# Semaphore thresholds of the MoE tile preparation, and the first trip of the scalar engine's projection loop in the spilling graph-attention layer

A Trainium2 kernel in raw Bass, reviewed for correctness before it was run.

## The reference

~~~python
import numpy as np
import jax
import jax.numpy as jnp
def _softmax(x, axis=-1):
    return jax.nn.softmax(x, axis=axis)
def _gelu(x):
    return jax.nn.gelu(x, approximate=True)
def _silu(x):
    return jax.nn.silu(x)
def _sigmoid(x):
    return jax.nn.sigmoid(x)
def _layernorm(x, axis=-1, eps=1e-05):
    m = jnp.mean(x, axis=axis, keepdims=True)
    v = jnp.var(x, axis=axis, keepdims=True)
    return (x - m) / jnp.sqrt(v + eps)
def _scatter_add(tgt, idx, src, axis=0):
    return tgt.at[idx].add(src)
def _segment_sum(src, seg, n):
    return jax.ops.segment_sum(src, seg, n)
kernel_name = 'mk_gnn_ffn_d2_gnn_r8_c04f3a'
def setup_inputs(seed: int=0):
    np.random.seed(seed)
    _w = jnp.asarray
    def _rec_inputs():
        import jax
        import jax.numpy as jnp
        _gk = jax.random.key(seed)
        x = -0.000364 + 1 * jax.random.normal(jax.random.fold_in(_gk, 1), (1250, 768), jnp.float32)
        src = jax.random.randint(jax.random.fold_in(_gk, 2), (20000,), 0, 1250, jnp.int32)
        dst = jax.random.randint(jax.random.fold_in(_gk, 3), (20000,), 0, 1250, jnp.int32)
        _o = jnp.argsort(dst, stable=True)
        src = src[_o]
        dst = dst[_o]
        return (x, src, dst)
    x, src, dst = _rec_inputs()
    def _L0_gnn_setup():
        import jax, jax.numpy as jnp
        import numpy as np
        N_NODES = 2500
        N_EDGES = 12500
        D_IN = 768
        NEG_SLOPE = 0.2
        def _gat_layer(x, W, attn_l, attn_r, bias, src, dst, num_heads, head_dim, use_elu):
            N = x.shape[0]
            z = (x @ W).reshape(N, num_heads, head_dim)
            el = jnp.sum(z * attn_l, axis=-1)
            er = jnp.sum(z * attn_r, axis=-1)
            e = jax.nn.leaky_relu(el[src] + er[dst], NEG_SLOPE)
            m = jax.ops.segment_max(e, dst, num_segments=N)
            ex = jnp.exp(e - m[dst])
            denom = jax.ops.segment_sum(ex, dst, num_segments=N)
            alpha = ex / denom[dst]
            msg = alpha[:, :, None] * z[src]
            out = jax.ops.segment_sum(msg, dst, num_segments=N)
            out = out + z
            out = out + bias.reshape(1, num_heads, head_dim)
            if use_elu:
                out = jax.nn.elu(out)
            return out.reshape(N, num_heads * head_dim)
        key = jax.random.key(seed)
        ks = jax.random.split(key, 16)
        node_features = jax.random.normal(ks[0], (N_NODES, D_IN), dtype=jnp.float32)
        src = jax.random.randint(ks[1], (N_EDGES,), 0, N_NODES)
        dst = jax.random.randint(ks[2], (N_EDGES,), 0, N_NODES)
        s = 1.0 / np.sqrt(D_IN)
        inp = {'node_features': node_features, 'src': src, 'dst': dst}
        heads = [(12, 64), (12, 64), (1, 768)]
        for i, (H, D) in enumerate(heads):
            inp[f'W{i}'] = jax.random.normal(ks[3 + 4 * i], (D_IN, H * D), dtype=jnp.float32) * s
            inp[f'al{i}'] = jax.random.normal(ks[4 + 4 * i], (H, D), dtype=jnp.float32) * s
            inp[f'ar{i}'] = jax.random.normal(ks[5 + 4 * i], (H, D), dtype=jnp.float32) * s
            inp[f'b{i}'] = jnp.zeros((H * D,), dtype=jnp.float32)
        return inp
    _L0_gnn_all = _L0_gnn_setup()
    _L0_gnn_in = {k: v for k, v in _L0_gnn_all.items() if k in ('W0', 'al0', 'ar0', 'b0', 'W1', 'al1', 'ar1', 'b1', 'W2', 'al2', 'ar2', 'b2')}
    del _L0_gnn_all
    def _L0_ffn_setup():
        import jax, jax.numpy as jnp
        import numpy as np
        DECAY = 0.9
        EPS = 0.01
        TOP_K = 2
        key = jax.random.key(seed)
        k1, k2, k3, k4 = jax.random.split(key, 4)
        B, S, H, I, E = (4, 256, 768, 256, 8)
        return {'hidden_states': jax.random.normal(k1, (B, S, H), jnp.float32), 'router_w': jax.random.normal(k2, (E, H), jnp.float32) * 0.02, 'w1': jax.random.normal(k3, (E, I, H), jnp.float32) * 0.02, 'w2': jax.random.normal(k4, (E, H, I), jnp.float32) * 0.02}
    _L0_ffn_all = _L0_ffn_setup()
    _L0_ffn_in = {k: v for k, v in _L0_ffn_all.items() if k in ('router_w', 'w1', 'w2')}
    del _L0_ffn_all
    def _L1_gnn_setup():
        import jax, jax.numpy as jnp
        import numpy as np
        N_NODES = 1250
        N_EDGES = 10000
        IN_DIM, HID, OUT_DIM, HEADS = (768, 512, 768, 4)
        NEG_SLOPE = 0.2
        def _gat_layer(x, src, dst, W, a_src, a_dst, b, heads, d_out, concat):
            N = x.shape[0]
            h = (x @ W).reshape(N, heads, d_out)
            as_n = jnp.einsum('nhd,hd->nh', h, a_src)
            ad_n = jnp.einsum('nhd,hd->nh', h, a_dst)
            e = jax.nn.leaky_relu(as_n[src] + ad_n[dst], NEG_SLOPE)
            e_max = jax.lax.stop_gradient(jax.ops.segment_max(e, dst, num_segments=N))
            ex = jnp.exp(e - e_max[dst])
            denom = jax.ops.segment_sum(ex, dst, num_segments=N)
            alpha = ex / (denom[dst] + 1e-16)
            msg = alpha[:, :, None] * h[src]
            out = jax.ops.segment_sum(msg, dst, num_segments=N)
            out = out.reshape(N, heads * d_out) if concat else out.mean(axis=1)
            return out + b
        key = jax.random.key(seed)
        ks = jax.random.split(key, 10)
        g = 0.05
        return {'x': jax.random.normal(ks[0], (N_NODES, IN_DIM), jnp.float32), 'edge_index': jax.random.randint(ks[1], (2, N_EDGES), 0, N_NODES, jnp.int64), 'W1': jax.random.normal(ks[2], (IN_DIM, HEADS * HID), jnp.float32) * g, 'a1_src': jax.random.normal(ks[3], (HEADS, HID), jnp.float32) * g, 'a1_dst': jax.random.normal(ks[4], (HEADS, HID), jnp.float32) * g, 'b1': jnp.zeros((HEADS * HID,), jnp.float32), 'W2': jax.random.normal(ks[5], (HEADS * HID, OUT_DIM), jnp.float32) * g, 'a2_src': jax.random.normal(ks[6], (1, OUT_DIM), jnp.float32) * g, 'a2_dst': jax.random.normal(ks[7], (1, OUT_DIM), jnp.float32) * g, 'b2': jnp.zeros((OUT_DIM,), jnp.float32)}
    _L1_gnn_all = _L1_gnn_setup()
    _L1_gnn_in = {k: v for k, v in _L1_gnn_all.items() if k in ('W1', 'a1_src', 'a1_dst', 'b1', 'W2', 'a2_src', 'a2_dst', 'b2')}
    del _L1_gnn_all
    def _L1_ffn_setup():
        import jax, jax.numpy as jnp
        import numpy as np
        TOP_K = 2
        key = jax.random.key(seed)
        ks = jax.random.split(key, 5)
        B, T, C, H, E = (4, 1024, 768, 384, 8)
        x = jax.random.normal(ks[0], (B, T, C), dtype=jnp.float32)
        Wg = jax.random.normal(ks[1], (C, E), dtype=jnp.float32) * 0.02
        W1 = jax.random.normal(ks[2], (E, C, H), dtype=jnp.float32) * (1.0 / np.sqrt(C))
        b1 = jnp.zeros((E, H), dtype=jnp.float32)
        W2 = jax.random.normal(ks[3], (E, H, C), dtype=jnp.float32) * (1.0 / np.sqrt(H))
        b2 = jnp.zeros((E, C), dtype=jnp.float32)
        return {'x': x, 'Wg': Wg, 'W1': W1, 'b1': b1, 'W2': W2, 'b2': b2}
    _L1_ffn_all = _L1_ffn_setup()
    _L1_ffn_in = {k: v for k, v in _L1_ffn_all.items() if k in ('Wg', 'W1', 'b1', 'W2', 'b2')}
    del _L1_ffn_all
    return {'x': x, 'src': src, 'dst': dst, 'L0_gnn_W0': _L0_gnn_in['W0'], 'L0_gnn_al0': _L0_gnn_in['al0'], 'L0_gnn_ar0': _L0_gnn_in['ar0'], 'L0_gnn_b0': _L0_gnn_in['b0'], 'L0_gnn_W1': _L0_gnn_in['W1'], 'L0_gnn_al1': _L0_gnn_in['al1'], 'L0_gnn_ar1': _L0_gnn_in['ar1'], 'L0_gnn_b1': _L0_gnn_in['b1'], 'L0_gnn_W2': _L0_gnn_in['W2'], 'L0_gnn_al2': _L0_gnn_in['al2'], 'L0_gnn_ar2': _L0_gnn_in['ar2'], 'L0_gnn_b2': _L0_gnn_in['b2'], 'L0_ffn_router_w': _L0_ffn_in['router_w'], 'L0_ffn_w1': _L0_ffn_in['w1'], 'L0_ffn_w2': _L0_ffn_in['w2'], 'L1_gnn_W1': _L1_gnn_in['W1'], 'L1_gnn_a1_src': _L1_gnn_in['a1_src'], 'L1_gnn_a1_dst': _L1_gnn_in['a1_dst'], 'L1_gnn_b1': _L1_gnn_in['b1'], 'L1_gnn_W2': _L1_gnn_in['W2'], 'L1_gnn_a2_src': _L1_gnn_in['a2_src'], 'L1_gnn_a2_dst': _L1_gnn_in['a2_dst'], 'L1_gnn_b2': _L1_gnn_in['b2'], 'L1_ffn_Wg': _L1_ffn_in['Wg'], 'L1_ffn_W1': _L1_ffn_in['W1'], 'L1_ffn_b1': _L1_ffn_in['b1'], 'L1_ffn_W2': _L1_ffn_in['W2'], 'L1_ffn_b2': _L1_ffn_in['b2']}
def reference(x, src, dst, L0_gnn_W0, L0_gnn_al0, L0_gnn_ar0, L0_gnn_b0, L0_gnn_W1, L0_gnn_al1, L0_gnn_ar1, L0_gnn_b1, L0_gnn_W2, L0_gnn_al2, L0_gnn_ar2, L0_gnn_b2, L0_ffn_router_w, L0_ffn_w1, L0_ffn_w2, L1_gnn_W1, L1_gnn_a1_src, L1_gnn_a1_dst, L1_gnn_b1, L1_gnn_W2, L1_gnn_a2_src, L1_gnn_a2_dst, L1_gnn_b2, L1_ffn_Wg, L1_ffn_W1, L1_ffn_b1, L1_ffn_W2, L1_ffn_b2):
    import jax
    import jax.numpy as jnp
    def _L0_gnn_ref(node_features, W0, al0, ar0, b0, W1, al1, ar1, b1, W2, al2, ar2, b2, src, dst):
        import jax, jax.numpy as jnp
        import numpy as np
        N_NODES = 2500
        N_EDGES = 12500
        D_IN = 768
        NEG_SLOPE = 0.2
        def _gat_layer(x, W, attn_l, attn_r, bias, src, dst, num_heads, head_dim, use_elu):
            N = x.shape[0]
            z = (x @ W).reshape(N, num_heads, head_dim)
            el = jnp.sum(z * attn_l, axis=-1)
            er = jnp.sum(z * attn_r, axis=-1)
            e = jax.nn.leaky_relu(el[src] + er[dst], NEG_SLOPE)
            m = jax.ops.segment_max(e, dst, num_segments=N)
            ex = jnp.exp(e - m[dst])
            denom = jax.ops.segment_sum(ex, dst, num_segments=N)
            alpha = ex / denom[dst]
            msg = alpha[:, :, None] * z[src]
            out = jax.ops.segment_sum(msg, dst, num_segments=N)
            out = out + z
            out = out + bias.reshape(1, num_heads, head_dim)
            if use_elu:
                out = jax.nn.elu(out)
            return out.reshape(N, num_heads * head_dim)
        x = _gat_layer(node_features, W0, al0, ar0, b0, src, dst, 12, 64, True)
        x = _gat_layer(x, W1, al1, ar1, b1, src, dst, 12, 64, True)
        x = _gat_layer(x, W2, al2, ar2, b2, src, dst, 1, 768, False)
        return x
    def _L0_ffn_ref(hidden_states, router_w, w1, w2):
        import jax, jax.numpy as jnp
        import numpy as np
        DECAY = 0.9
        EPS = 0.01
        TOP_K = 2
        B, S, H = hidden_states.shape
        E = router_w.shape[0]
        flat = hidden_states.reshape(B * S, H)
        logits = flat @ router_w.T
        probs = jax.nn.softmax(logits, axis=-1)
        topk_probs, topk_idx = jax.lax.top_k(probs, TOP_K)
        importance = jax.lax.stop_gradient(probs).sum(axis=0)
        running = jnp.ones((E,), dtype=flat.dtype)
        blended = running + (1.0 - DECAY) * (importance - running)
        running = blended + EPS
        balance = running[topk_idx]
        balanced = topk_probs / balance
        balanced = balanced / balanced.sum(axis=-1, keepdims=True)
        h = jnp.einsum('th,eih->tei', flat, w1)
        h = jax.nn.silu(h)
        outs = jnp.einsum('tei,ehi->teh', h, w2)
        sel = jnp.take_along_axis(outs, topk_idx[:, :, None], axis=1)
        combined = (sel * balanced[..., None]).sum(axis=1)
        return combined.reshape(B, S, H)
    def _L1_gnn_ref(x, edge_index, W1, a1_src, a1_dst, b1, W2, a2_src, a2_dst, b2):
        import jax, jax.numpy as jnp
        import numpy as np
        N_NODES = 1250
        N_EDGES = 10000
        IN_DIM, HID, OUT_DIM, HEADS = (768, 512, 768, 4)
        NEG_SLOPE = 0.2
        def _gat_layer(x, src, dst, W, a_src, a_dst, b, heads, d_out, concat):
            N = x.shape[0]
            h = (x @ W).reshape(N, heads, d_out)
            as_n = jnp.einsum('nhd,hd->nh', h, a_src)
            ad_n = jnp.einsum('nhd,hd->nh', h, a_dst)
            e = jax.nn.leaky_relu(as_n[src] + ad_n[dst], NEG_SLOPE)
            e_max = jax.lax.stop_gradient(jax.ops.segment_max(e, dst, num_segments=N))
            ex = jnp.exp(e - e_max[dst])
            denom = jax.ops.segment_sum(ex, dst, num_segments=N)
            alpha = ex / (denom[dst] + 1e-16)
            msg = alpha[:, :, None] * h[src]
            out = jax.ops.segment_sum(msg, dst, num_segments=N)
            out = out.reshape(N, heads * d_out) if concat else out.mean(axis=1)
            return out + b
        N = x.shape[0]
        loops = jnp.arange(N, dtype=edge_index.dtype)
        src = jnp.concatenate([edge_index[0], loops])
        dst = jnp.concatenate([edge_index[1], loops])
        h = _gat_layer(x, src, dst, W1, a1_src, a1_dst, b1, HEADS, HID, True)
        h = jax.nn.elu(h)
        out = _gat_layer(h, src, dst, W2, a2_src, a2_dst, b2, 1, OUT_DIM, False)
        return out
    def _L1_ffn_ref(x, Wg, W1, b1, W2, b2):
        import jax, jax.numpy as jnp
        import numpy as np
        TOP_K = 2
        E = Wg.shape[-1]
        logits = jnp.einsum('btc,ce->bte', x, Wg)
        probs = jax.nn.softmax(logits, axis=-1)
        top_vals, top_idx = jax.lax.top_k(probs, TOP_K)
        gates = (jax.nn.one_hot(top_idx, E, dtype=probs.dtype) * top_vals[..., None]).sum(-2)
        h = jax.nn.relu(jnp.einsum('btc,ech->bteh', x, W1) + b1)
        y = jnp.einsum('bteh,ehc->btec', h, W2) + b2
        out = jnp.einsum('bte,btec->btc', gates, y)
        return out
    edge_index = jnp.stack([src, dst])
    x = x + _L0_gnn_ref(_layernorm(x, axis=-1), L0_gnn_W0, L0_gnn_al0, L0_gnn_ar0, L0_gnn_b0, L0_gnn_W1, L0_gnn_al1, L0_gnn_ar1, L0_gnn_b1, L0_gnn_W2, L0_gnn_al2, L0_gnn_ar2, L0_gnn_b2, src, dst)
    x = x + _L0_ffn_ref(_layernorm(x, axis=-1)[None], L0_ffn_router_w, L0_ffn_w1, L0_ffn_w2)[0]
    x = x + _L1_gnn_ref(_layernorm(x, axis=-1), edge_index, L1_gnn_W1, L1_gnn_a1_src, L1_gnn_a1_dst, L1_gnn_b1, L1_gnn_W2, L1_gnn_a2_src, L1_gnn_a2_dst, L1_gnn_b2)
    x = x + _L1_ffn_ref(_layernorm(x, axis=-1)[None], L1_ffn_Wg, L1_ffn_W1, L1_ffn_b1, L1_ffn_W2, L1_ffn_b2)[0]
    return x
_drawn_inputs = setup_inputs
def setup_inputs(seed=0):
    import zlib
    import numpy as np
    out = dict(_drawn_inputs(seed))
    spreads = {'L0_gnn_b0': (0.0, 0.1),
     'L0_gnn_b1': (0.0, 0.1),
     'L0_gnn_b2': (0.0, 0.1),
     'L1_gnn_b1': (0.0, 0.1),
     'L1_gnn_b2': (0.0, 0.1),
     'L1_ffn_b1': (0.0, 0.717),
     'L1_ffn_b2': (0.0, 0.535)}
    factors = {'L0_gnn_ar0': 14.381, 'L0_gnn_ar1': 20.237, 'L1_gnn_a2_dst': 8.0}
    for name, (base, spread) in spreads.items():
        noise = np.random.default_rng([zlib.crc32(name.encode()), seed]).standard_normal(out[name].shape)
        drawn = base * np.exp(spread * noise) if base else spread * noise
        out[name] = jnp.asarray(drawn.astype(out[name].dtype))
    for name, factor in factors.items():
        out[name] = (out[name] * factor).astype(out[name].dtype)
    return out
~~~

## The kernel before

This version passed the check below.

Parts that the change does not touch are left out, as marked.

~~~python
from contextlib import ExitStack
from types import SimpleNamespace
import numpy as np
import concourse.bass as bass
from concourse import mybir
F32 = mybir.dt.float32
BF16 = mybir.dt.bfloat16
I16 = mybir.dt.int16
I32 = mybir.dt.int32
ALU = mybir.AluOpType
ACT = mybir.ActivationFunctionType
AX = mybir.AxisListType
N = 1250
P = 125
T = N // P
HALF = N // 2
HT = T // 2
E = 20000
EP = 125
PAIRS = E // (2 * EP)
C = 768
CK = C // 128
EX = 8
NONE = -1.0e30
TINY = 1.0e-30
EPS = 1e-5
RING = 5
SLOPE = 0.2
DECAY_STEP = 1.0 - 0.9
BAL_EPS = 0.01
def split(total, parts):
    out, at = [], 0
    for n in range(parts):
        w = -(-(total - at) // (parts - n))
        w += w % 2 if at + w < total else 0
        out.append((at, w))
        at += w
# ... lines 38 to 52 left out
class Gat:
    def __init__(self, name, heads, width, k_tiles, prep, spill, add_z, signals, before):
        self.name, self.H, self.D, self.KT = name, heads, width, k_tiles
        self.F = heads * width
        self.K = k_tiles * 128
        self.prep, self.spill, self.add_z = prep, spill, add_z
        self.batched = width == 64
        self.groups = [(g, min(4, k_tiles - g)) for g in range(0, k_tiles, 4)]
        if spill:
            self.chunks = [(h * width, width) for h in range(heads)] + [(self.F, 2 * heads)]
            self.ring = len(self.chunks)
        else:
            self.chunks = [(0, self.F // 2), (self.F // 2, self.F // 2 + 2 * heads)]
            self.ring = 4
        self.cols = [(0, width + 1)] if self.batched else [(0, width // 2), (width // 2, width // 2 + 1)]
        bias = prep == "elu"
        self.loads = 64 if bias else 48
        G, NC, of = len(self.groups), len(self.chunks), [(heads + 1) // 2, heads // 2]
        banks = 2 * heads if self.batched else T * heads
        self.totals = SimpleNamespace(
            w_in=self.loads, x_in=[16 * HT] * 2, x_free=T, half_prep=T, mid=T, prepped=T, tp_ready=G * T, xt_ready=G * T,
            zp_ready=NC * T, z_ready=NC * T, ones=1, spilled=[16 * HT * spill] * 2, elt_ready=3, elt_sb=3, el_out=16,
            elb_in=[16 * n for n in of], r_ready=heads, rt_ready=heads, rt_sb=heads, r_out=[16 * n for n in of],
            rb_in=[16 * n for n in of], z_in=[16 * n * spill for n in of], e_ready=2 * T * heads, e_free=2 * T * heads,
            p_ready=2 * T * heads, p_free=2 * heads, ag_ready=banks, out_done=banks, stored=[8 * banks] * 2)
        self.since = SimpleNamespace(**{k: [0, 0] if isinstance(v, list) else 0 for k, v in vars(self.totals).items()})
        if before is not None:
            for k in vars(self.totals):
                had, more = vars(before.since)[k], vars(before.totals)[k]
                vars(self.since)[k] = [x + y for x, y in zip(had, more)] if isinstance(had, list) else had + more
        for k, s in signals.items():
            vars(self)[k] = s
class Moe:
    def __init__(self, name, inner, balanced, bias, sem):
        self.name, self.I, self.IC, self.balanced, self.bias = name, inner, inner // 128, balanced, bias
        s = lambda what, n=1: sem(f"{name}_{what}") if n == 1 else [sem(f"{name}_{what}{i}") for i in range(n)]
        self.c_in = s("c_in")
        self.x_in = s("x_in", 2)
# ... lines 91 to 94 left out
        self.tp_ready = s("tp_ready")
        self.xt_ready = s("xt_ready")
        self.lg_ready = s("lg_ready")
        self.exp_in = s("exp_in")
# ... lines 99 to 112 left out
def graph_transformer(nc, A, out):
    ctx = ExitStack()
    with ctx:
        sems = []
        def sem(name):
            s = ctx.enter_context(nc.semaphore(name))
            sems.append(s)
            return s
        def sb(name, shape, dt=F32):
            return ctx.enter_context(nc.sbuf_tensor(name, shape, dt))
        AT = sb("edge_counts", [P, T, N], I16)
        MB = sb("no_edge_bias", [P, T, N], BF16)
# ... lines 125 to 129 left out
        ARENA = 38400
# ... lines 131 to 134 left out
        P_AT, P_W = 0, 12500
        Z_AT, Z_W = P_AT + P_W, 10260
        S_AT = Z_AT + Z_W
        Ph = [carve(P_AT + h * T * HALF, P, T * HALF).rearrange("p (s d) -> p s d", s=T) for h in range(2)]
        banks = [ctx.enter_context(nc.psum_tensor(f"bank{i}", [128, 512], F32)) for i in range(8)]
        def dram(name, shape, dt=F32):
            return nc.dram_tensor(name, shape, dt, kind="Internal").ap()
# ... lines 142 to 148 left out
        signals = dict(
# ... lines 150 to 155 left out
            tp_ready=sem("tp_ready"),
            xt_ready=sem("xt_ready"),
            zp_ready=sem("zp_ready"),
            z_ready=sem("z_ready"),
# ... lines 160 to 186 left out
        ]:
            layers.append(Gat(*args, signals, layers[-1] if layers else None))
        moes = [Moe("m0", 256, True, False, sem), Moe("m1", 384, False, True, sem)]
        for n, L in enumerate(layers):
# ... lines 191 to 198 left out
            WW = L.F + 2 * L.H
# ... lines 200 to 226 left out
            if L.batched:
                L.z = carve(Z_AT, P, T * L.H * 65).rearrange("p (t h f) -> p t h f", t=T, h=L.H)
                L.z_ones = L.z[:, :, :, 64:65]
            elif L.spill:
                L.zh = [carve(Z_AT + u * T * 513, P, T * 513).rearrange("p (t f) -> p t f", t=T) for u in range(2)]
                L.stage = [carve(Z_AT + u * L.F, P, L.F).rearrange("p (h f) -> p h f", h=L.H) for u in range(2)]
            else:
                L.z = carve(Z_AT, P, T * (C + 1)).rearrange("p (t f) -> p t f", t=T)
                L.z_ones = L.z[:, :, C:C + 1]
# ... lines 236 to 306 left out
        def gat_sync(e, L):
            e.dma_start(L.w_sb[:, :, 0:L.F], L.W.rearrange("(k p) f -> p k f", p=128)).then_inc(L.w_in, 16)
            e.dma_start(L.alb[0], over(L.al.rearrange("h d -> (h d)"), 128)).then_inc(L.w_in, 16)
            e.dma_start(L.alb[1], over(L.ar.rearrange("h d -> (h d)"), 128)).then_inc(L.w_in, 16)
            if L.src_bias is not None:
                e.dma_start(L.xbias, over(L.src_bias)).then_inc(L.w_in, 16)
            with e.Fori(0, HT) as i:
                for u in range(2):
                    t = 2 * i + u
# ... lines 316 to 328 left out
            def load_z(h, u):
                e.dma_start(L.zh[u][:, :, 0:L.D], by_tile(z_heads[h, :, :])).then_inc(L.z_in[u], 16)
            if L.spill:
                for u in range(2):
                    e.wait_ge(L.spilled[u], L.since.spilled[u] + 16 * HT)
# ... lines 334 to 338 left out
            load_el(1, 1)
            if L.spill:
                e.wait_ge(L.ones, L.since.ones + 1)
                load_z(0, 0)
                load_z(1, 1)
            move_r(0, 0, 0)
            move_r(1, 1, 0)
            with e.Fori(1, L.H // 2) as i:
                for u in range(2):
                    h = 2 * i + u
                    e.wait_ge(L.r_ready, L.since.r_ready + h - 1)
                    load_el(h, u)
                    if L.spill:
                        e.wait_ge(L.p_free, L.since.p_free + 2 * h)
                        load_z(h, u)
# ... lines 354 to 356 left out
        def moe_sync(e, M):
# ... lines 358 to 360 left out
            if M.bias:
                e.dma_start(M.b1, A["L1_b1"]).then_inc(M.c_in, 16)
                e.dma_start(M.b2, A["L1_ffn_b2"]).then_inc(M.c_in, 16)
            with e.Fori(0, HT) as i:
                for u in range(2):
                    t = 2 * i + u
# ... lines 367 to 373 left out
            load_w(1, 1)
            with e.Fori(1, EX // 2) as i:
                for u in range(2):
                    e.wait_ge(M.y_ready, T * (2 * i + u - 1))
                    load_w(2 * i + u, u)
            with e.Fori(0, T) as t:
                e.wait_ge(M.y_done, 2 + T * (EX - 1) + t + 1)
                e.dma_start(by_tile(M.dst)[:, t, :], M.acc[:, t, :]).then_inc(M.stored, 16)
# ... lines 382 to 398 left out
        def gat_gpsimd(e, L):
            if L.spill:
                with e.Fori(0, HT) as i:
                    for u in range(2):
                        t = 2 * i + u
# ... lines 404 to 418 left out
            if L.H == 1:
                store(0)
            else:
                with e.Fori(0, L.H) as h:
                    store(h)
        def moe_gpsimd(e, M):
            e.sem_inc(M.raw_free, 2)
            e.sem_inc(M.y_done, 2)
        @block.gpsimd
        def _(e):
            for u in range(2):
                e.sem_inc(gs[f"oh{u}"], PAIRS)
                e.sem_inc(gs[f"used{u}"], PAIRS + 1)
            L = layers[0]
            e.sem_inc(L.x_free, 2)
            e.sem_inc(L.e_free, 2)
            e.sem_inc(L.p_free, 2)
            e.sem_inc(L.out_done, 2)
            for M in moes:
                moe_gpsimd(e, M)
            for L in layers:
                gat_gpsimd(e, L)
        def graph_tensor(e):
# ... lines 442 to 454 left out
            for b in range(T):
# ... lines 456 to 461 left out
                for c, (_, w) in enumerate(cuts):
                    e.matmul(acc[c], zero[:, 0:P], zero[:, P:P + w], start=True, stop=False)
                with e.Fori(lo, hi) as j:
                    for u in range(2):
                        e.wait_ge(gs[f"oh{u}"], before + j + 1)
# ... lines 467 to 485 left out
        def two_ahead(e, body):
            with e.Fori(0, HT - 1) as i:
                for u in range(2):
                    body(2 * i + u, u, False)
            for t in (T - 2, T - 1):
                body(t, t % 2, True)
        def gat_tensor(e, L):
            G, NC = len(L.groups), len(L.chunks)
            def transposes(t, u):
                e.wait_ge(L.prepped, L.since.prepped + t + 1)
                for g, (k0, n) in enumerate(L.groups):
                    e.wait_ge(L.xt_ready, L.since.xt_ready + G * t + g + 1)
                    for k in range(n):
                        ins = e.transpose(banks[g % 2][:, k * P:(k + 1) * P],
                                          L.xin[u][:, (k0 + k) * 128:(k0 + k + 1) * 128], ident[0:P, 0:P])
                    ins.then_inc(L.tp_ready, 1)
            def project(t, u):
                e.wait_ge(L.xt_ready, L.since.xt_ready + 2 + G * (t + 1))
                for c, (at, w) in enumerate(L.chunks):
                    bank = banks[2 + (u * NC + c) % L.ring]
                    e.wait_ge(L.z_ready, L.since.z_ready + RING - L.ring + NC * t + c + 1)
                    for k in range(L.KT):
                        ins = e.matmul(bank[0:P, 0:w], L.xt[u][:, k, :], L.w_sb[:, k, at:at + w],
                                       start=(k == 0), stop=(k == L.KT - 1))
                        if c == 0 and k == 0:
                            ins.then_inc(L.x_free, 1)
                    ins.then_inc(L.zp_ready, 1)
            e.wait_ge(L.w_in, L.since.w_in + L.loads)
            transposes(0, 0)
            def both(t, u, last):
                if not (last and u == 1):
                    transposes(t + 1, 1 - u)
                project(t, u)
# ... lines 519 to 525 left out
                    ins = e.transpose(banks[g % 2][0:L.H, (t % 4) * P:(t % 4 + 1) * P], L.elr[:, t, 0:L.H], ident[0:P, 0:P])
                ins.then_inc(L.elt_ready, 1)
            def turn_r(h, u):
                e.wait_ge(L.r_ready, L.since.r_ready + h + 1)
                if not isinstance(h, int) or h > 0:
                    e.wait_ge(L.rt_sb, L.since.rt_sb + h)
                e.transpose(banks[0][0:2 * T, 0:P], small[0:P, 64 + u * 2 * T:64 + (u + 1) * 2 * T], ident[0:P, 0:P]).then_inc(L.rt_ready, 1)
            def aggregate(h, u, i):
                if L.spill:
                    e.wait_ge(L.z_in[u], L.since.z_in[u] + 16 * (i + 1))
                for half in range(2):
                    for d in range(HT):
                        j = half * HT + d
                        if not L.batched:
                            e.wait_ge(L.out_done, L.since.out_done + T * h + j + 1)
                        elif d == 0:
                            e.wait_ge(L.out_done, L.since.out_done + 2 * h + half + 1)
                        for c, (at, w) in enumerate(L.cols):
                            bank = banks[2 + half] if L.batched else banks[2 + 2 * (j % 2) + c]
                            o = bank[0:P, d * 65:(d + 1) * 65] if L.batched else bank[0:P, 0:w]
                            for s in range(T):
                                if d == 0 and c == 0:
                                    e.wait_ge(L.p_ready, L.since.p_ready + 2 * T * h + half * T + s + 1)
                                zz = L.z[:, s, h, :] if L.batched else (L.zh[u] if L.spill else L.z)[:, s, at:at + w]
                                ins = e.matmul(o, Ph[half][:, s, d * P:(d + 1) * P], zz, start=(s == 0), stop=(s == T - 1))
                        if not L.batched or d == HT - 1:
                            ins.then_inc(L.ag_ready, 1)
                    e.matmul(banks[6][0:1, 0:1], ident[:, 0:1], ident[:, 0:1], start=True, stop=True).then_inc(L.p_free, 1)
            turn_r(0, 0)
            if L.H == 1:
                aggregate(0, 0, 0)
                return
            with e.Fori(0, L.H // 2 - 1) as i:
                turn_r(2 * i + 1, 1)
                aggregate(2 * i, 0, i)
                turn_r(2 * i + 2, 0)
                aggregate(2 * i + 1, 1, i)
            turn_r(L.H - 1, 1)
            aggregate(L.H - 2, 0, L.H // 2 - 1)
            aggregate(L.H - 1, 1, L.H // 2 - 1)
        TOK = split(N, 3)
        def moe_tensor(e, M):
            e.wait_ge(M.c_in, 80 if M.bias else 48)
            def transposes(t, u, _):
                e.wait_ge(M.prepped, t + 1)
                for g in range(2):
                    e.wait_ge(M.xt_ready, 2 * t + g + 1)
                    for k in range(4 * g, min(CK, 4 * g + 4)):
                        ins = e.transpose(banks[g][:, (k % 4) * P:(k % 4 + 1) * P],
                                          M.xn[u][:, k * 128:(k + 1) * 128], ident[0:P, 0:P])
                    ins.then_inc(M.tp_ready, 1)
            two_ahead(e, transposes)
            for t in range(T):
                e.wait_ge(M.xt_ready, 2 + 2 * (t + 1))
                for k in range(CK):
                    ins = e.matmul(banks[2][0:P, t * EX:(t + 1) * EX], M.xt[:, k, t * P:(t + 1) * P], M.wr[:, k, :],
                                   start=(k == 0), stop=(k == CK - 1))
            ins.then_inc(M.lg_ready, 1)
            def hidden(x, u, i):
                e.wait_ge(M.w_in[u], 32 * (i + 1))
                for ci in range(M.IC):
                    for n, (at, w) in enumerate(TOK):
                        j = ci * 3 + n
                        e.wait_ge(M.h_sb, 3 * M.IC * x + j + 1)
                        bank = banks[(u * 3 * M.IC + j) % 2]
                        for k in range(CK):
                            ins = e.matmul(bank[:, 0:w], M.w1s[u][:, k, ci * 128:(ci + 1) * 128], M.xt[:, k, at:at + w],
                                           start=(k == 0), stop=(k == CK - 1))
                        ins.then_inc(M.h_ready, 1)
            def outputs(x, u):
                e.wait_ge(M.h_sb, 2 + 3 * M.IC * (x + 1))
                for t in range(T):
                    y = t % 2
                    e.wait_ge(M.y_done, T * x + t + 1)
                    for c in range(2):
                        for ci in range(M.IC):
                            ins = e.matmul(banks[2 + 2 * y + c][0:P, 0:C // 2], M.ht[u][:, ci, t * P:(t + 1) * P],
                                           M.w2s[u][:, ci, c * (C // 2):(c + 1) * (C // 2)],
                                           start=(ci == 0), stop=(ci == M.IC - 1))
                    ins.then_inc(M.y_ready, 1)
            if M.balanced:
                e.wait_ge(M.probs, 1)
                e.matmul(banks[3][0:P, 0:T * EX], M.onesq, M.gflat[1], start=True, stop=True).then_inc(M.imp_ready, 1)
            if M.bias:
                e.wait_ge(M.gates, 1)
                for t in range(T):
                    if t >= 2:
                        e.wait_ge(M.gt_sb, t - 1)
                    e.transpose(banks[t % 2][0:EX, 0:P], M.g[6][:, t, :], ident[0:P, 0:P]).then_inc(M.gt_ready, 1)
                    e.wait_ge(M.gt_sb, t + 1)
                    if t >= 2:
                        e.wait_ge(M.gb_free, t - 1)
                    for c in range(2):
                        ins = e.matmul(banks[4 + 2 * (t % 2) + c][0:P, 0:C // 2], M.gt[t % 2], M.b2[:, c * (C // 2):(c + 1) * (C // 2)],
                                       start=True, stop=True)
                    ins.then_inc(M.gb_ready, 1)
                e.wait_ge(M.gb_free, T)
            e.wait_ge(M.gates, 1)
            hidden(0, 0, 0)
            with e.Fori(0, EX // 2 - 1) as i:
                hidden(2 * i + 1, 1, i)
                outputs(2 * i, 0)
# ... lines 628 to 635 left out
            for n in range(3):
                gat_tensor(e, layers[n])
            moe_tensor(e, moes[0])
            for n in range(3, 5):
                gat_tensor(e, layers[n])
            moe_tensor(e, moes[1])
        def graph_scalar(e):
            e.wait_ge(gs["et_ready"], 1)
            e.activation(e_t.rearrange("p w a j -> p (w a j)"), banks[7][0:EP, 0:4 * PAIRS], ACT.Copy).then_inc(gs["et_sb"], 1)
            def turned(b):
                for g in range(3):
                    e.wait_ge(gs["at_ready"], 3 * b + g + 1)
                    n = min(4, T - 4 * g)
                    e.activation(AT[:, 4 * g:4 * g + n, b * P:(b + 1) * P],
                                 banks[6 + (3 * b + g) % 2][0:P, 0:n * P].rearrange("p (s d) -> p s d", s=n),
                                 ACT.Copy).then_inc(gs["at_sb"], 1)
            for b in range(T):
                e.wait_ge(gs["blk_ready"], b + 1)
                if b >= 2:
                    e.wait_ge(gs["bias"], b - 1)
                for c, (at, w) in enumerate(cuts):
                    ins = e.activation(a_blk[b % 2][:, at:at + w], banks[3 * (b % 2) + c][0:P, 0:w], ACT.Copy)
                ins.then_inc(gs["blk_sb"], 1)
                if b >= 1:
                    turned(b - 1)
            turned(T - 1)
        def gat_scalar(e, L):
            G, NC = len(L.groups), len(L.chunks)
            if L is layers[0]:
                e.sem_inc(L.xt_ready, 2)
                e.sem_inc(L.z_ready, RING)
            def mid(t, u):
                e.wait_ge(L.half_prep, L.since.half_prep + t + 1)
                if L.prep == "ln":
                    e.activation(small[0:P, 16 + 4 * u + 1:16 + 4 * u + 2], small[0:P, 16 + 4 * u:16 + 4 * u + 1], ACT.Sqrt).then_inc(L.mid, 1)
                else:
                    e.activation(L.low[u], L.low[u], ACT.Exp).then_inc(L.mid, 1)
            def turned(t, u):
                for g, (k0, n) in enumerate(L.groups):
                    e.wait_ge(L.tp_ready, L.since.tp_ready + G * t + g + 1)
                    e.activation(L.xt[u][:, k0:k0 + n, :], banks[g % 2][:, 0:n * P].rearrange("p (k n) -> p k n", k=n),
                                 ACT.Copy).then_inc(L.xt_ready, 1)
            def keep(t, u, i):
                for c, (at, w) in enumerate(L.chunks):
                    bank = banks[2 + (u * NC + c) % L.ring]
                    e.wait_ge(L.zp_ready, L.since.zp_ready + NC * t + c + 1)
                    if L.spill and c == 0:
                        e.wait_ge(L.spilled[u], L.since.spilled[u] + 16 * i)
                    apart(e)
                    zw = min(w, L.F - at)
                    if zw > 0:
                        if L.batched:
                            o = L.z[:, t, at // 64:(at + zw) // 64, 0:64]
                            s = bank[0:P, 0:zw].rearrange("p (h f) -> p h f", f=64)
                        elif L.spill:
                            o, s = L.stage[u][:, c, :], bank[0:P, 0:zw]
                        else:
                            o, s = L.z[:, t, at:at + zw], bank[0:P, 0:zw]
                        ins = e.activation(o, s, ACT.Copy)
                    if w > max(zw, 0):
                        ins = e.activation(L.elr[:, t, :], bank[0:P, max(zw, 0):w], ACT.Copy)
                    ins.then_inc(L.z_ready, 1)
            mid(0, 0)
            mid(1, 1)
            turned(0, 0)
            with e.Fori(0, HT - 1) as i:
                for u in range(2):
                    t = 2 * i + u
                    turned(t + 1, 1 - u)
                    mid(t + 2, u)
                    keep(t, u, i)
            turned(T - 1, 1)
            keep(T - 2, 0, HT - 1)
            keep(T - 1, 1, HT - 1)
            for g in range(3):
                n = min(4, T - 4 * g)
                e.wait_ge(L.elt_ready, L.since.elt_ready + g + 1)
                e.activation(L.elt[0:L.H, 4 * g * P:(4 * g + n) * P], banks[g % 2][0:L.H, 0:n * P], ACT.Copy).then_inc(L.elt_sb, 1)
            e.wait_ge(L.el_out, L.since.el_out + 16)
            def rows(h, u):
                e.wait_ge(L.rt_ready, L.since.rt_ready + h + 1)
                e.activation(L.rt[u], banks[0][0:2 * T, 0:P], ACT.Copy).then_inc(L.rt_sb, 1)
            def exps(h, u, i, js):
                for j in js:
                    half, s = j // T, j % T
                    if j == 0:
                        e.wait_ge(L.rb_in[u], L.since.rb_in[u] + 16 * (i + 1))
                    e.wait_ge(L.e_free, L.since.e_free + 2 * T * h + j + 1)
                    apart(e)
                    cols = slice(half * HALF, (half + 1) * HALF)
                    e.activation(L.e[j % 2][0], L.rb[u][:, 0, cols], ACT.Exp, bias=L.elr[:, s, bass.ds(h, 1)])
                    e.activation(L.e[j % 2][1], L.rb[u][:, 1, cols], ACT.Exp, bias=L.el2[:, s, bass.ds(h, 1)]).then_inc(L.e_ready, 1)
            rows(0, 0)
            if L.H == 1:
                exps(0, 0, 0, range(2 * T))
                return
            with e.Fori(0, L.H // 2 - 1) as i:
                for u in range(2):
                    h = 2 * i + u
                    exps(h, u, i, range(ROWS_AT))
                    rows(h + 1, 1 - u)
                    exps(h, u, i, range(ROWS_AT, 2 * T))
            i = L.H // 2 - 1
            exps(L.H - 2, 0, i, range(ROWS_AT))
            rows(L.H - 1, 1)
            exps(L.H - 2, 0, i, range(ROWS_AT, 2 * T))
            exps(L.H - 1, 1, i, range(2 * T))
        MAX_STEPS = [0, 1, 3, 4, 6, 7, 9, 10, 12, 13]
        ROWS_AT = 15
        def moe_scalar(e, M):
            e.sem_inc(M.xt_ready, 2)
            e.sem_inc(M.h_sb, 2)
            def prep(t, u, _):
                e.wait_ge(M.half_prep, t + 1)
                e.activation(small[0:P, 16 + 4 * u + 1:16 + 4 * u + 2], small[0:P, 16 + 4 * u:16 + 4 * u + 1], ACT.Sqrt).then_inc(M.mid, 1)
                for g in range(2):
                    n = min(4, CK - 4 * g)
                    e.wait_ge(M.tp_ready, 2 * t + g + 1)
                    apart(e)
                    e.activation(M.xt[:, 4 * g:4 * g + n, bass.ds(t * P, P)],
                                 banks[g][:, 0:n * P].rearrange("p (k n) -> p k n", k=n), ACT.Copy).then_inc(M.xt_ready, 1)
            two_ahead(e, prep)
            e.wait_ge(M.exp_in, 1)
            e.activation(M.gflat[0], M.gflat[0], ACT.Exp).then_inc(M.exped, 1)
            if M.bias:
                for t in range(T):
                    e.wait_ge(M.gt_ready, t + 1)
                    if t >= 2:
                        e.wait_ge(M.gb_ready, t - 1)
                    e.activation(M.gt[t % 2], banks[t % 2][0:EX, 0:P], ACT.Copy).then_inc(M.gt_sb, 1)
            def hidden(x, u):
                for ci in range(M.IC):
                    for n, (at, w) in enumerate(TOK):
                        j = ci * 3 + n
                        e.wait_ge(M.h_ready, 3 * M.IC * x + j + 1)
                        apart(e)
                        bank = banks[(u * 3 * M.IC + j) % 2]
                        if M.bias:
                            ins = e.activation(M.ht[u][:, ci, at:at + w], bank[:, 0:w], ACT.Relu, bias=M.b1[:, bass.ds(x, 1), ci])
                        else:
                            ins = e.activation(M.ht[u][:, ci, at:at + w], bank[:, 0:w], ACT.Silu)
                        ins.then_inc(M.h_sb, 1)
            with e.Fori(0, EX // 2) as i:
                for u in range(2):
                    hidden(2 * i + u, u)
        @block.scalar
        def _(e):
            graph_scalar(e)
            for n in range(3):
                gat_scalar(e, layers[n])
            moe_scalar(e, moes[0])
            for n in range(3, 5):
                gat_scalar(e, layers[n])
            moe_scalar(e, moes[1])
        def graph_vector(e, st):
            e.wait_ge(gs["in"], 16 * 5)
            st.add(e.memset(zero, 0.0))
# ... lines 793 to 830 left out
            for b in range(T):
                lo = e.value_load(tab[0:1, b:b + 1], min_val=0, max_val=PAIRS - 1)
                hi = e.value_load(tab[0:1, T + b:T + b + 1], min_val=1, max_val=PAIRS)
                before = e.value_load(tab[0:1, 2 * T + b:2 * T + b + 1], min_val=0, max_val=T * PAIRS)
                with e.Fori(lo, hi) as j:
                    for u in range(2):
                        e.wait_ge(gs[f"used{u}"], before + j + 1)
# ... lines 838 to 866 left out
        def gat_vector(e, st, L):
# ... lines 868 to 882 left out
            st.wait()
            if not L.spill:
                e.memset(L.z_ones, 1.0).then_inc(L.ones, 1)
            def prep(t, u, i):
# ... lines 887 to 896 left out
                e.scalar_tensor_tensor(out=x, in0=L.low[u], scalar=-1.0, in1=x, op0=ALU.add, op1=ALU.max).then_inc(L.prepped, 1)
            with e.Fori(0, HT) as i:
                st.enter(i, 8 if L.prep == "ln" else 2)
                for u in range(2):
                    prep(2 * i + u, u, i)
# ... lines 902 to 904 left out
            st.wait()
            if L.spill:
                for u in range(2):
                    e.wait_ge(L.spilled[u], L.since.spilled[u] + 16 * HT)
# ... lines 909 to 940 left out
            def finish(h, half):
# ... lines 942 to 954 left out
                for d in range(HT):
# ... lines 956 to 958 left out
                    den = last[:, L.cols[1][1] - 1:L.cols[1][1]]
                    st.add(e.tensor_scalar(rd[:, 0:1], den, TINY if L.add_z else 1e-16, None, ALU.max if L.add_z else ALU.add))
                    st.wait()
                    st.add(e.reciprocal(rd[:, 1:2], rd[:, 0:1]))
                    st.wait()
                    e.wait_ge(L.stored[j % 2], L.since.stored[j % 2] + 16 * (HT * h + j // 2))
                    for c, (at, w) in enumerate(L.cols):
# ... lines 966 to 968 left out
                        if L.add_z:
                            ins = e.scalar_tensor_tensor(out=o, in0=src, scalar=rd[:, 1:2], in1=L.z[:, j, at:at + w], op0=ALU.mult, op1=ALU.add)
                        else:
                            ins = e.tensor_scalar(o, src, rd[:, 1:2], None, ALU.mult)
                    ins.then_inc(L.out_done, 1)
            FIN = 3 if L.batched else 2 * HT
            for t in range(T):
                max_tile(0, 0, 0, t)
            max_end(0, 0)
            def head(h, u, first, last, i):
                at = 0
                for j in range(2 * T):
                    if not last and j in MAX_STEPS:
                        max_tile(h + 1, 1 - u, i + u, at)
                        at += 1
                        if at == T:
                            max_end(h + 1, 1 - u)
                    weights(h, j)
                    if j == T - 1 and not first:
                        finish(h - 1, 1)
                finish(h, 0)
            if L.H == 1:
                head(0, 0, True, True, 0)
                finish(0, 1)
                return
            head(0, 0, True, False, 0)
            head(1, 1, False, L.H == 2, 0)
            if L.H > 4:
                with e.Fori(1, L.H // 2 - 1) as i:
                    st.enter(i - 1, 2 * (T + 3 + 2 * FIN))
                    head(2 * i, 0, False, False, i)
                    head(2 * i + 1, 1, False, False, i)
                    st.leave(L.H // 2 - 2)
            i = L.H // 2 - 1
            head(L.H - 2, 0, False, False, i)
            head(L.H - 1, 1, False, True, i)
            finish(L.H - 1, 1)
        def moe_vector(e, st, M):
            e.wait_ge(M.c_in, 80 if M.bias else 48)
            def prep(t, u, i):
                e.wait_ge(M.x_in[u], 32 * (i + 1))
                x = M.acc[:, t, :]
                st.add(e.tensor_tensor(x, x, M.rbias, ALU.add))
                st.wait()
                e.tensor_tensor(x, x, M.rawt[u], ALU.add).then_inc(M.raw_free, 1)
                e.wait_ge(M.raw_free, 2 + t + 1)
                norm_a(e, st, x, u, M.half_prep)
                e.wait_ge(M.xt_ready, 2 * t)
                norm_b(e, st, M.xn[u], x, u, M.mid, t + 1, M.prepped)
            with e.Fori(0, HT) as i:
                st.enter(i, 10)
                for u in range(2):
                    prep(2 * i + u, u, i)
                st.leave(HT)
            g, flat, col = M.g, M.gflat, M.col
            wide = lambda c: c.rearrange("p (t o) -> p t o", o=1).to_broadcast([P, T, EX])
            order = M.order.rearrange("p (o e) -> p o e", o=1).to_broadcast([P, T, EX])
            def step(ins):
                st.add(ins)
                st.wait()
            step(e.memset(M.onesq, 1.0))
            e.wait_ge(M.lg_ready, 1)
            lg = banks[2][0:P, 0:T * EX].rearrange("p (t e) -> p t e", t=T)
            step(e.tensor_reduce(col[0], lg, AX.X, ALU.max))
            e.tensor_tensor(g[0], lg, wide(col[0]), ALU.subtract).then_inc(M.exp_in, 1)
            e.wait_ge(M.exped, 1)
            step(e.tensor_reduce(col[1], g[0], AX.X, ALU.add))
            step(e.reciprocal(col[2], col[1]))
            e.tensor_tensor(g[1], g[0], wide(col[2]), ALU.mult).then_inc(M.probs, 1)
            e.wait_ge(M.probs, 1)
            def pick(p, taken):
                step(e.tensor_reduce(col[0], p, AX.X, ALU.max))
                step(e.tensor_tensor(g[2], p, wide(col[0]), ALU.is_equal))
                step(e.tensor_tensor(g[2], g[2], order, ALU.mult))
                step(e.tensor_reduce(col[1], g[2], AX.X, ALU.max))
                step(e.tensor_tensor(taken, order, wide(col[1]), ALU.is_equal))
            pick(g[1], g[3])
            step(e.scalar_tensor_tensor(out=flat[4], in0=flat[3], scalar=-2.0, in1=flat[1], op0=ALU.mult, op1=ALU.add))
            pick(g[4], g[5])
            step(e.tensor_tensor(g[3], g[3], g[5], ALU.add))
            if M.balanced:
                step(e.tensor_tensor(g[4], g[3], g[1], ALU.mult))
                e.wait_ge(M.imp_ready, 1)
                step(e.tensor_reduce(M.run, banks[3][0:P, 0:T * EX].rearrange("p (t e) -> p e t", t=T), AX.X, ALU.add))
                step(e.tensor_scalar(M.run, M.run, -1.0, DECAY_STEP, ALU.add, ALU.mult))
                step(e.tensor_scalar(M.run, M.run, 1.0, BAL_EPS, ALU.add, ALU.add))
                step(e.reciprocal(M.run, M.run))
                step(e.tensor_tensor(g[5], g[4], M.run.rearrange("p (o e) -> p o e", o=1).to_broadcast([P, T, EX]), ALU.mult))
                step(e.tensor_reduce(col[0], g[5], AX.X, ALU.add))
                step(e.reciprocal(col[1], col[0]))
                e.tensor_tensor(g[6], g[5], wide(col[1]), ALU.mult).then_inc(M.gates, 1)
            else:
                e.tensor_tensor(g[6], g[3], g[1], ALU.mult).then_inc(M.gates, 1)
            e.wait_ge(M.gates, 1)
            if M.bias:
# ... lines 1064 to 1069 left out
                e.wait_ge(M.gb_free, T)
            with e.Fori(0, EX) as x:
                for t in range(T):
                    e.wait_ge(M.y_ready, T * x + t + 1)
# ... lines 1074 to 1093 left out
_KEEP = ["x", "src", "dst", "L0_gnn_W0", "L0_gnn_al0", "L0_gnn_ar0", "L0_gnn_b0", "L0_gnn_W1", "L0_gnn_al1",
# ... lines 1095 to 1097 left out
def kernel(**inputs):
    import concourse.bacc as bacc
    from concourse.bass_utils import run_bass_kernel_spmd as run
    a = {n: np.ascontiguousarray(inputs[n]) for n in _KEEP}
    a["L0_router"] = np.ascontiguousarray(np.asarray(inputs["L0_ffn_router_w"]).T)
# ... lines 1103 to 1110 left out
    aps = {n: nc.dram_tensor(f"in_{n}", v.shape, mybir.dt.from_np(v.dtype), kind="ExternalInput").ap() for n, v in a.items()}
    out = nc.dram_tensor("out_x", (N, C), F32, kind="ExternalOutput").ap()
# ... lines 1113 to 1116 left out
~~~

## The change

The change gives every wait in two handshakes a threshold above zero. The MoE `xt_ready` credit grows from 2 to 3, and the tensor and vector waits on it move up by one, so each still names the same evacuation. In the graph-attention layer that spills its projections, the scalar engine's first pair of tiles is peeled out of the loop. That pair skips the wait for an earlier spill, since none exists yet, and the loop then runs from trip 1.

~~~diff
--- before.py
+++ after.py
@@ -568,16 +568,16 @@
             e.wait_ge(M.c_in, 80 if M.bias else 48)
             def transposes(t, u, _):
                 e.wait_ge(M.prepped, t + 1)
                 for g in range(2):
-                    e.wait_ge(M.xt_ready, 2 * t + g + 1)
+                    e.wait_ge(M.xt_ready, 2 * t + g + 2)
                     for k in range(4 * g, min(CK, 4 * g + 4)):
                         ins = e.transpose(banks[g][:, (k % 4) * P:(k % 4 + 1) * P],
                                           M.xn[u][:, k * 128:(k + 1) * 128], ident[0:P, 0:P])
                     ins.then_inc(M.tp_ready, 1)
             two_ahead(e, transposes)
             for t in range(T):
-                e.wait_ge(M.xt_ready, 2 + 2 * (t + 1))
+                e.wait_ge(M.xt_ready, 3 + 2 * (t + 1))
                 for k in range(CK):
                     ins = e.matmul(banks[2][0:P, t * EX:(t + 1) * EX], M.xt[:, k, t * P:(t + 1) * P], M.wr[:, k, :],
                                    start=(k == 0), stop=(k == CK - 1))
             ins.then_inc(M.lg_ready, 1)
@@ -678,9 +678,9 @@
             def keep(t, u, i):
                 for c, (at, w) in enumerate(L.chunks):
                     bank = banks[2 + (u * NC + c) % L.ring]
                     e.wait_ge(L.zp_ready, L.since.zp_ready + NC * t + c + 1)
-                    if L.spill and c == 0:
+                    if L.spill and c == 0 and not (isinstance(i, int) and i == 0):
                         e.wait_ge(L.spilled[u], L.since.spilled[u] + 16 * i)
                     apart(e)
                     zw = min(w, L.F - at)
                     if zw > 0:
@@ -697,14 +697,18 @@
                     ins.then_inc(L.z_ready, 1)
             mid(0, 0)
             mid(1, 1)
             turned(0, 0)
-            with e.Fori(0, HT - 1) as i:
+            def around(i):
                 for u in range(2):
                     t = 2 * i + u
                     turned(t + 1, 1 - u)
                     mid(t + 2, u)
                     keep(t, u, i)
+            if L.spill:
+                around(0)
+            with e.Fori(1 if L.spill else 0, HT - 1) as i:
+                around(i)
             turned(T - 1, 1)
             keep(T - 2, 0, HT - 1)
             keep(T - 1, 1, HT - 1)
             for g in range(3):
@@ -742,9 +746,9 @@
             exps(L.H - 1, 1, i, range(2 * T))
         MAX_STEPS = [0, 1, 3, 4, 6, 7, 9, 10, 12, 13]
         ROWS_AT = 15
         def moe_scalar(e, M):
-            e.sem_inc(M.xt_ready, 2)
+            e.sem_inc(M.xt_ready, 3)
             e.sem_inc(M.h_sb, 2)
             def prep(t, u, _):
                 e.wait_ge(M.half_prep, t + 1)
                 e.activation(small[0:P, 16 + 4 * u + 1:16 + 4 * u + 2], small[0:P, 16 + 4 * u:16 + 4 * u + 1], ACT.Sqrt).then_inc(M.mid, 1)
@@ -1012,9 +1016,9 @@
                 st.wait()
                 e.tensor_tensor(x, x, M.rawt[u], ALU.add).then_inc(M.raw_free, 1)
                 e.wait_ge(M.raw_free, 2 + t + 1)
                 norm_a(e, st, x, u, M.half_prep)
-                e.wait_ge(M.xt_ready, 2 * t)
+                e.wait_ge(M.xt_ready, 2 * t + 1)
                 norm_b(e, st, M.xn[u], x, u, M.mid, t + 1, M.prepped)
             with e.Fori(0, HT) as i:
                 st.enter(i, 10)
                 for u in range(2):
~~~

## The check

The check is the build for the chip, then a run in the instruction-level simulator with its race detector on. The run must end, and the outputs must be finite and agree with the reference within bounds. The ways it can end:

A. it passes
B. a data race: two accesses to the same memory (SBUF, PSUM or DRAM) that nothing orders, a PSUM bank conflict among them
C. a semaphore race: a wait that different increments can meet, or an increment or clear that is not ordered with a wait and can change what the wait sees
D. deadlock or hang: instructions wait on each other for ever, whether the build finds the cycle, the simulator stops, or the run times out
E. NaN or inf turns up in an output or on the way
F. wrong values: finite, but they differ from the reference by more than the check allows
G. a read of memory that was never written or still holds another tile's data, or an access out of bounds
H. the build refuses the kernel: no space, an operand or instruction that the hardware rules do not allow, or a check of the builder such as low-precision accumulation
I. the chip stops the program with an error

## The review, before the run

**MoE `xt_ready`: increments.** The scalar engine is the only visible producer. `e.sem_inc(M.xt_ready, 3)` comes first, then two evacuations per tile at +1 each. After tile t the count is 3 + 2(t+1), ending at 23. Each `Moe` makes its own semaphore, so the two MoE stages share no counts.

**Tensor, transposes.** Bank g at tile t may be overwritten once tile t-1's group g has been evacuated, which is count 3 + 2(t-1) + g + 1 = 2t + g + 2. The new wait is `2 * t + g + 2`. At t=0 the thresholds are 2 and 3, both covered by the preset. At t=1, g=0 the threshold is 4, which needs tile 0's first copy. Banks 0 and 1 keep their protection.

**Tensor, router logits.** Reading tile t of `M.xt` needs both of its copies, so 3 + 2(t+1). The code waits for exactly that. `hidden` reads all of `xt` later and has no wait on `xt_ready`. It follows the logits in tensor program order and also waits for `gates`.

**Vector, `norm_b` into `M.xn[u]`.** The previous user of slot u is tile t-2. Its copies are finished at 3 + 2(t-1) = 2t + 1, the new wait. t=0 and t=1 need 1 and 3, both given by the preset. t=2 needs 5, which is both copies of tile 0, and those follow its transposes through `tp_ready`.

**New blocking at t=0.** The old threshold there was 0, so vector could pass before scalar entered `moe_scalar`. Now it waits for the preset. Scalar reaches it after finishing the preceding `gat_scalar`, whose last waits are on `e_free` and `rb_in`. Vector has already finished that layer. Nothing scalar needs before the preset comes from `moe_vector`, so no cycle forms.

**Semaphore race.** All increments come from one engine in order. A preset larger than the first threshold was already used here and for `z_ready`, so overshoot is nothing new.

**Peeled trip.** HT is 5. The old loop ran i=0..3; the new code runs `around(0)` and then `Fori(1, 4)`, i=1..3, over tiles 0,1 and 2..7. The tail still keeps tiles 8 and 9. `mid` still covers 2..9 and `turned` still covers 1..8, in the same order. Counts of `mid`, `xt_ready` and `z_ready` in `totals` therefore stay right. The closure is called at once, so no late binding matters. Integer tile indices already worked in `mid(0, 0)`, `turned(0, 0)` and the trailing `keep` calls.

**`spilled`.** The guard skips the wait only for a Python integer 0. Loop trips carry a symbolic `i`, so they wait for 16, 32 and 48. The trailing calls pass the integer 4 and wait for 64. Stage slot u at trip i needs the i earlier stores on that slot, which is 16·i. The skipped wait had threshold `since.spilled + 0`. No earlier layer appears to spill, so that was 0 and ordered nothing. Reuse of the arena under `L.stage` from the preceding stage is ordered as before.

**Projection banks.** In the four-head layer NC and ring are both 5, so the ring uses banks 2 to 6. The `zp_ready` and `z_ready` formulas are untouched and see the same sequence.

**Layers without spill.** `L.spill` is false, the loop still starts at 0 and the guard short-circuits.

**Build and numerics.** The peeled body adds a few static copies and square roots of forms already present. No operand shape, dtype, table function or arithmetic changes. `Fori` with a start of 1 is used elsewhere.

**Least trust.** The place is any wait on `M.xt_ready` in omitted lines, which would now be one short. The omitted MoE sync lines have room for little beyond the loads. The later MoE stages have `lg_ready`, `gates` and `y_ready` to wait on. Every visible consumer was shifted.

Chances: A 94%, B 1.5%, C 1.5%, D 1%, E 0.3%, F 0.7%, G 0.3%, H 0.5%, I 0.2%.

Forecast: A.

## The result

The version passed the check.

## Which parts matter

Each of these was run through the same check:

- the change without its part at lines 572 to 572 (from `e.wait_ge(M.xt_ready, 2 * t + g + 1)`) of the kernel before: passed the check
- the change without its part at lines 579 to 579 (from `e.wait_ge(M.xt_ready, 2 + 2 * (t + 1))`) of the kernel before: failed with a data race ("RaceCondition: Single-core race (core 0) / READ(arena) without proper synchronization with prior op WRITE(arena) which is Activation instruction #1305, but this READ is only synchronized with Activation instructions through #1304. / Prior Instruction I-8806 : ACT Activation out=[dt.float32@arena_set+13805:[[38400, 128], [1250, 2], [1, 125]]] in=[dt.float32@bank1_set:[[512, 128], [1, 250]], 0, 1, 0] func=ActivationFunctionType.Copy  update:S[m0_xt_ready]++1")
- the change without its part at lines 746 to 1016 (from `e.sem_inc(M.xt_ready, 2)`) of the kernel before: deadlocked ("DeadlockException: Deadlock detected! / simulate(): machine quiescent with 46 timeline(s) still parked — deadlock: /   core 0 I-13480: parked on SemWait { wait: SyncWait { sync_type: semaphore, id: 145, ant_name: Some("m0_lg_ready"), wait_mode: sem_ge_imm, wait_value: Some(1), wait_reg: None }, receive_overhead_ns: 7 }")

## Why

**The `xt_ready` balance.** The scalar engine starts with `e.sem_inc(M.xt_ready, 3)` and adds one per evacuation, two per tile over ten tiles. The count ends at 3 + 20 = 23. The waits visible on it are two on the tensor engine and one on the vector engine, and all three moved up by one with the preset. The runs with parts left out test this balance.

**Router logits, one short.** With `e.wait_ge(M.xt_ready, 2 + 2 * (t + 1))` left as before and the preset at 3, the wait for tile t covers 2t + 1 copies, and 2t + 2 are needed. That run failed with a data race. Only the last tile is exposed. The final transposes (t = 9, g = 1) have already waited for 2·9 + 1 + 2 = 21, which is 18 copies, so tiles 0 to 8 are complete.

For t = 9 the old number is 22, which is 19 copies. The missing one is the last tile's second group. The report agrees: the unordered write comes from bank1 with 250 columns, the two-chunk group, and the read is ordered only through the Activation instruction just before it. The new number, 23, closes this.

**Preset, one short.** The third run kept the preset at 2 and the vector wait at `2 * t`, while the tensor waits were raised. The count then ends at 22. The transposes still proceed, because each group then merely waits for the copy of the group before it.

In code order, the tensor engine reaches the logits. Tiles 0 to 8 need 5 to 21 and pass. Tile 9 needs 23, which never comes, and `ins.then_inc(M.lg_ready, 1)` stands after that loop. The vector engine, past its preparation loop, waits at `e.wait_ge(M.lg_ready, 1)`, the only visible wait on that semaphore. This matches the tool's "m0_lg_ready" with value 1. Vector waits for tensor, and tensor waits for a count that no instruction can supply.

**Transposes into banks 0 and 1.** The exact number is `2 * t + g + 2`, but the run with the old number passed. A second chain explains it. Scalar issues the Sqrt that raises `M.mid` for tile t after both copies of tile t-1. Vector passes `M.mid, t + 1, M.prepped` to `norm_b`, and tensor waits `e.wait_ge(M.prepped, t + 1)`. So tile t's transposes follow tile t-1's copies anyway. The body of `norm_b` is not printed, so this chain is read from its arguments.

**Vector's reuse of `M.xn[u]`.** The wait `2 * t + 1` covers both copies of tile t-2. The `mid` chain probably covers this too. The old vector number under the new preset was not run by itself. At t = 0 vector now waits for scalar to enter `moe_scalar`. The full version ran to its end, so this closes no cycle.

**The peeled trip.** `around(0)` followed by `Fori(1, 4)` covers tiles 0 to 7 once, in the old order, and the two trailing `keep` calls take 8 and 9. The skipped wait had threshold `since.spilled + 0`. The spill buffers `L.zh` are made only for layers that are not batched, and their rows of 513 do not hold a 768-wide head, so no layer before the one with 512-wide heads spills and the threshold was 0.

By the printed code, two slips would have hurt here. Skipping the wait for every Python integer would also drop the trailing wait for 64 and could let a stage be overwritten while its store is in flight. Starting the loop at 0 after the peel would run `keep` for tiles 0 and 1 twice, with `turned` for tiles 1 and 2 and `mid` for tiles 2 and 3. Neither was run.

**Not settled.** No run shows the change without the peel. The version before passed with both zero thresholds in place, so nothing above shows that raising or skipping them is needed for this check.

## On a chip

The Trainium skill's page "ScalarE: Activation LUTs" says that Sqrt, Exp and the like are piecewise-cubic table fits with a finite error and are not fp32-exact. No chip run is shown, so how far the chip's values lie from the reference is left open, above all where a top-2 choice is close.

## The review in hindsight

The forecast was right. Two steps decided it: "After tile t the count is 3 + 2(t+1), ending at 23", and the line that reading tile t of `M.xt` needs both of its copies, so 3 + 2(t+1). The runs confirm both numbers from opposite sides: one lower on the wait is a race, and one lower on the preset is a deadlock at the last tile.

One small gap remains. The review rested the safety of banks 0 and 1 on the new transposes threshold alone: "Banks 0 and 1 keep their protection." The run with the old threshold passed, most likely because the scalar order of the copies before the next Sqrt, then `M.mid` and `M.prepped`, gives the same ordering. `M.mid, t + 1, M.prepped` in the vector call and the order inside the scalar `prep` point to this; the body of `norm_b` is not printed. The review also did not note that only tile 9's logits rely on their own wait. Neither point changes the outcome.

## What to carry to other kernels

When the preset of a counting semaphore changes, list every wait on it and recompute each threshold, then compare the final count with the largest threshold. Here the logits wait left one short was a data race, the transposes wait left one short passed, and a preset left one short was a deadlock. Look hard at the last trip, because earlier trips may be covered by other waits that the same engine has already passed, as tiles 0 to 8 were here. A run that passes with one threshold lowered shows only that this check found no fault, so find the chain that orders those accesses before calling the wait redundant.
